# Where the hi/lo mask column for the split cumulative sums is initialised, and the setup semaphore counts around it

A Trainium2 kernel in raw Bass, reviewed for correctness before it was run.

## The reference

~~~python
import numpy as np
import jax
import jax.numpy as jnp
def _softmax(x, axis=-1):
    return jax.nn.softmax(x, axis=axis)
def _gelu(x):
    return jax.nn.gelu(x, approximate=True)
def _silu(x):
    return jax.nn.silu(x)
def _sigmoid(x):
    return jax.nn.sigmoid(x)
def _layernorm(x, axis=-1, eps=1e-05):
    m = jnp.mean(x, axis=axis, keepdims=True)
    v = jnp.var(x, axis=axis, keepdims=True)
    return (x - m) / jnp.sqrt(v + eps)
def _scatter_add(tgt, idx, src, axis=0):
    return tgt.at[idx].add(src)
def _segment_sum(src, seg, n):
    return jax.ops.segment_sum(src, seg, n)
kernel_name = 'mk_decoder_postln_d1_seqx_r8_23420b'
def setup_inputs(seed: int=0):
    np.random.seed(seed)
    _w = jnp.asarray
    def _rec_inputs():
        import jax
        import jax.numpy as jnp
        _rk = jax.random.key(seed)
        x = -7.109e-05 + 0.9999 * jax.random.normal(jax.random.fold_in(_rk, 1), (8, 128, 512), jnp.float32)
        _lenS = 128 - jax.random.randint(jax.random.fold_in(_rk, 7), (8,), 0, max(1, 128 // 4) + 1, jnp.int32)
        _lenS2 = 128 - jax.random.randint(jax.random.fold_in(_rk, 8), (8,), 0, max(1, 128 // 4) + 1, jnp.int32)
        _ctx_4096P = jax.random.normal(jax.random.fold_in(_rk, 11), (8, 16, 512), jnp.float32)
        _ctx_4096c = jax.random.dirichlet(jax.random.fold_in(_rk, 511), 0.3 * jnp.ones((16,), jnp.float32), (8, 128))
        _ctx_4096t = jnp.einsum('bsk,bkd->bsd', _ctx_4096c, _ctx_4096P)
        _ctx_4096t = _ctx_4096t * jax.lax.rsqrt(jnp.mean(jnp.square(_ctx_4096t)) + 1e-12) * 0.953939
        ctx_4096 = -0.00010331 + 0.999899 * (_ctx_4096t + 0.3 * jax.random.normal(jax.random.fold_in(_rk, 611), (8, 128, 512), jnp.float32))
        return (x, ctx_4096)
    x, ctx_4096 = _rec_inputs()
    def _L0_attn_setup():
        import jax, jax.numpy as jnp
        import numpy as np
        D_MODEL = 512
        D_XB = 128
        D_INNER = 512
        HEADDIM = 128
        DSTATE = 128
        NHEADS = D_INNER // HEADDIM
        DCONV = 4
        INTER = 1792
        EPS = 1e-05
        CHUNK = 128
        def rmsnorm(x, w):
            return x * jax.lax.rsqrt(jnp.mean(x * x, axis=-1, keepdims=True) + EPS) * w
        def silu(x):
            return x * jax.nn.sigmoid(x)
        def mamba2(x, w_in, conv_w, conv_b, A_log, D, dt_bias, w_out):
            B, L, _ = x.shape
            H, P, N = (NHEADS, HEADDIM, DSTATE)
            G = D_XB // P
            rep = H // G
            zxbcdt = x @ w_in.T
            z, xs, Bs, Cs, dt = jnp.split(zxbcdt, [D_INNER, D_INNER + D_XB, D_INNER + 2 * D_XB, 2 * D_INNER + 2 * D_XB], axis=-1)
            xBC = jnp.concatenate([xs, Bs, Cs], axis=-1)
            conv = jax.lax.conv_general_dilated(xBC.transpose(0, 2, 1), conv_w[:, None, :], (1,), [(DCONV - 1, 0)], feature_group_count=conv_w.shape[0])
            xBC = silu(conv.transpose(0, 2, 1) + conv_b)
            xs, Bs, Cs = jnp.split(xBC, [D_XB, 2 * D_XB], axis=-1)
            dt = jax.nn.softplus(dt + dt_bias)
            A = -jnp.exp(A_log)
            xh = jnp.repeat(xs.reshape(B, L, G, P), rep, axis=2)
            Bh = jnp.repeat(Bs.reshape(B, L, G, N), rep, axis=2)
            Ch = Cs.reshape(B, L, H, N)
            c, Q = (L // CHUNK, CHUNK)
            a = (dt * A).reshape(B, c, Q, H).transpose(0, 1, 3, 2)
            dtc = dt.reshape(B, c, Q, H).transpose(0, 1, 3, 2)
            Xc = xh.reshape(B, c, Q, H, P).transpose(0, 1, 3, 2, 4)
            Bc = Bh.reshape(B, c, Q, H, N).transpose(0, 1, 3, 2, 4)
            Cc = Ch.reshape(B, c, Q, H, N).transpose(0, 1, 3, 2, 4)
            cs = jnp.cumsum(a, axis=-1)
            tri = jnp.tril(jnp.ones((Q, Q), bool))
            Ldec = jnp.where(tri, jnp.exp(cs[..., :, None] - cs[..., None, :]), 0.0)
            Xdt = Xc * dtc[..., None]
            att = jnp.einsum('bchqn,bchkn->bchqk', Cc, Bc) * Ldec
            Yd = jnp.einsum('bchqk,bchkp->bchqp', att, Xdt)
            dec_end = jnp.exp(cs[..., -1:] - cs)
            states = jnp.einsum('bchq,bchqn,bchqp->bchpn', dec_end, Bc, Xdt)
            g = jnp.exp(cs[..., -1])
            def step(S, inp):
                gk, st = inp
                return (gk[:, :, None, None] * S + st, S)
            S0 = jnp.zeros((B, H, P, N), x.dtype)
            _, prev = jax.lax.scan(step, S0, (g.transpose(1, 0, 2), states.transpose(1, 0, 2, 3, 4)))
            prev = prev.transpose(1, 0, 2, 3, 4)
            Yo = jnp.einsum('bchqn,bchpn,bchq->bchqp', Cc, prev, jnp.exp(cs))
            Y = (Yd + Yo).transpose(0, 1, 3, 2, 4).reshape(B, L, H, P)
            Y = Y + D[:, None] * xh
            y = Y.reshape(B, L, D_INNER) * silu(z)
            return y @ w_out.T
        key = jax.random.key(seed)
        ks = jax.random.split(key, 10)
        B, L = (2, 256)
        proj_out = 2 * D_INNER + 2 * D_XB + NHEADS
        conv_dim = 2 * D_XB + D_INNER
        return {'hidden_states': jax.random.normal(ks[0], (B, L, D_MODEL), jnp.float32), 'w_in': jax.random.normal(ks[1], (proj_out, D_MODEL), jnp.float32) * 0.02, 'conv_w': jax.random.normal(ks[2], (conv_dim, DCONV), jnp.float32) * 0.1, 'conv_b': jnp.zeros((conv_dim,), jnp.float32), 'A_log': jnp.log(jnp.arange(1, NHEADS + 1, dtype=jnp.float32)), 'D': jnp.ones((NHEADS,), jnp.float32), 'dt_bias': jax.random.normal(ks[3], (NHEADS,), jnp.float32) * 0.1, 'w_out': jax.random.normal(ks[4], (D_MODEL, D_INNER), jnp.float32) * 0.02, 'ln1_w': jnp.ones((D_MODEL,), jnp.float32), 'ln2_w': jnp.ones((D_MODEL,), jnp.float32), 'gate_w': jax.random.normal(ks[5], (INTER, D_MODEL), jnp.float32) * 0.02, 'up_w': jax.random.normal(ks[6], (INTER, D_MODEL), jnp.float32) * 0.02, 'down_w': jax.random.normal(ks[7], (D_MODEL, INTER), jnp.float32) * 0.02}
    _L0_attn_all = _L0_attn_setup()
    _L0_attn_in = {k: v for k, v in _L0_attn_all.items() if k in ('w_in', 'conv_w', 'conv_b', 'A_log', 'D', 'dt_bias', 'w_out', 'ln1_w', 'ln2_w', 'gate_w', 'up_w', 'down_w')}
    del _L0_attn_all
    def _L0_xattn_setup():
        import jax, jax.numpy as jnp
        import numpy as np
        key = jax.random.key(seed)
        k1, k2 = jax.random.split(key)
        B, Lq, Lk, D = (16, 128, 256, 512)
        query = jax.random.normal(k1, (B, Lq, D), dtype=jnp.float32)
        key_t = jax.random.normal(k2, (B, Lk, D), dtype=jnp.float32)
        return {'query': query, 'key': key_t}
    _L0_xattn_all = _L0_xattn_setup()
    _L0_xattn_in = {k: v for k, v in _L0_xattn_all.items() if k in ()}
    del _L0_xattn_all
    def _L0_ffn_setup():
        import jax, jax.numpy as jnp
        import numpy as np
        NUM_EXPERTS = 4
        HIDDEN = 512
        RANK = 8
        ALPHA = 8.0
        SCALE = ALPHA / RANK
        key = jax.random.key(seed)
        ks = jax.random.split(key, 6)
        B, T, H, E, R = (4, 512, HIDDEN, NUM_EXPERTS, RANK)
        x = jax.random.normal(ks[0], (B, T, H), dtype=jnp.float32)
        W_up = jax.random.normal(ks[1], (H, H), dtype=jnp.float32) / np.sqrt(H)
        gate_w = jax.random.normal(ks[2], (E, H), dtype=jnp.float32) / np.sqrt(H)
        expert_bias = jnp.zeros((E,), dtype=jnp.float32)
        lora_A = jax.random.normal(ks[3], (E, R, H), dtype=jnp.float32) / np.sqrt(H)
        lora_B = jax.random.normal(ks[4], (E, H, R), dtype=jnp.float32) * 0.01
        return {'x': x, 'W_up': W_up, 'gate_w': gate_w, 'expert_bias': expert_bias, 'lora_A': lora_A, 'lora_B': lora_B}
    _L0_ffn_all = _L0_ffn_setup()
    _L0_ffn_in = {k: v for k, v in _L0_ffn_all.items() if k in ('W_up', 'gate_w', 'expert_bias', 'lora_A', 'lora_B')}
    del _L0_ffn_all
    return {'x': x, 'ctx_4096': ctx_4096, 'L0_attn_w_in': _L0_attn_in['w_in'], 'L0_attn_conv_w': _L0_attn_in['conv_w'], 'L0_attn_conv_b': _L0_attn_in['conv_b'], 'L0_attn_A_log': _L0_attn_in['A_log'], 'L0_attn_D': _L0_attn_in['D'], 'L0_attn_dt_bias': _L0_attn_in['dt_bias'], 'L0_attn_w_out': _L0_attn_in['w_out'], 'L0_attn_ln1_w': _L0_attn_in['ln1_w'], 'L0_attn_ln2_w': _L0_attn_in['ln2_w'], 'L0_attn_gate_w': _L0_attn_in['gate_w'], 'L0_attn_up_w': _L0_attn_in['up_w'], 'L0_attn_down_w': _L0_attn_in['down_w'], 'L0_ffn_W_up': _L0_ffn_in['W_up'], 'L0_ffn_gate_w': _L0_ffn_in['gate_w'], 'L0_ffn_expert_bias': _L0_ffn_in['expert_bias'], 'L0_ffn_lora_A': _L0_ffn_in['lora_A'], 'L0_ffn_lora_B': _L0_ffn_in['lora_B']}
def reference(x, ctx_4096, L0_attn_w_in, L0_attn_conv_w, L0_attn_conv_b, L0_attn_A_log, L0_attn_D, L0_attn_dt_bias, L0_attn_w_out, L0_attn_ln1_w, L0_attn_ln2_w, L0_attn_gate_w, L0_attn_up_w, L0_attn_down_w, L0_ffn_W_up, L0_ffn_gate_w, L0_ffn_expert_bias, L0_ffn_lora_A, L0_ffn_lora_B):
    import jax
    import jax.numpy as jnp
    def _L0_attn_ref(hidden_states, w_in, conv_w, conv_b, A_log, D, dt_bias, w_out, ln1_w, ln2_w, gate_w, up_w, down_w):
        import jax, jax.numpy as jnp
        import numpy as np
        D_MODEL = 512
        D_XB = 128
        D_INNER = 512
        HEADDIM = 128
        DSTATE = 128
        NHEADS = D_INNER // HEADDIM
        DCONV = 4
        INTER = 1792
        EPS = 1e-05
        CHUNK = 128
        def rmsnorm(x, w):
            return x * jax.lax.rsqrt(jnp.mean(x * x, axis=-1, keepdims=True) + EPS) * w
        def silu(x):
            return x * jax.nn.sigmoid(x)
        def mamba2(x, w_in, conv_w, conv_b, A_log, D, dt_bias, w_out):
            B, L, _ = x.shape
            H, P, N = (NHEADS, HEADDIM, DSTATE)
            G = D_XB // P
            rep = H // G
            zxbcdt = x @ w_in.T
            z, xs, Bs, Cs, dt = jnp.split(zxbcdt, [D_INNER, D_INNER + D_XB, D_INNER + 2 * D_XB, 2 * D_INNER + 2 * D_XB], axis=-1)
            xBC = jnp.concatenate([xs, Bs, Cs], axis=-1)
            conv = jax.lax.conv_general_dilated(xBC.transpose(0, 2, 1), conv_w[:, None, :], (1,), [(DCONV - 1, 0)], feature_group_count=conv_w.shape[0])
            xBC = silu(conv.transpose(0, 2, 1) + conv_b)
            xs, Bs, Cs = jnp.split(xBC, [D_XB, 2 * D_XB], axis=-1)
            dt = jax.nn.softplus(dt + dt_bias)
            A = -jnp.exp(A_log)
            xh = jnp.repeat(xs.reshape(B, L, G, P), rep, axis=2)
            Bh = jnp.repeat(Bs.reshape(B, L, G, N), rep, axis=2)
            Ch = Cs.reshape(B, L, H, N)
            c, Q = (L // CHUNK, CHUNK)
            a = (dt * A).reshape(B, c, Q, H).transpose(0, 1, 3, 2)
            dtc = dt.reshape(B, c, Q, H).transpose(0, 1, 3, 2)
            Xc = xh.reshape(B, c, Q, H, P).transpose(0, 1, 3, 2, 4)
            Bc = Bh.reshape(B, c, Q, H, N).transpose(0, 1, 3, 2, 4)
            Cc = Ch.reshape(B, c, Q, H, N).transpose(0, 1, 3, 2, 4)
            cs = jnp.cumsum(a, axis=-1)
            tri = jnp.tril(jnp.ones((Q, Q), bool))
            Ldec = jnp.where(tri, jnp.exp(cs[..., :, None] - cs[..., None, :]), 0.0)
            Xdt = Xc * dtc[..., None]
            att = jnp.einsum('bchqn,bchkn->bchqk', Cc, Bc) * Ldec
            Yd = jnp.einsum('bchqk,bchkp->bchqp', att, Xdt)
            dec_end = jnp.exp(cs[..., -1:] - cs)
            states = jnp.einsum('bchq,bchqn,bchqp->bchpn', dec_end, Bc, Xdt)
            g = jnp.exp(cs[..., -1])
            def step(S, inp):
                gk, st = inp
                return (gk[:, :, None, None] * S + st, S)
            S0 = jnp.zeros((B, H, P, N), x.dtype)
            _, prev = jax.lax.scan(step, S0, (g.transpose(1, 0, 2), states.transpose(1, 0, 2, 3, 4)))
            prev = prev.transpose(1, 0, 2, 3, 4)
            Yo = jnp.einsum('bchqn,bchpn,bchq->bchqp', Cc, prev, jnp.exp(cs))
            Y = (Yd + Yo).transpose(0, 1, 3, 2, 4).reshape(B, L, H, P)
            Y = Y + D[:, None] * xh
            y = Y.reshape(B, L, D_INNER) * silu(z)
            return y @ w_out.T
        res = hidden_states
        h = rmsnorm(hidden_states, ln1_w)
        h = res + mamba2(h, w_in, conv_w, conv_b, A_log, D, dt_bias, w_out)
        res = h
        h2 = rmsnorm(h, ln2_w)
        mlp = silu(h2 @ gate_w.T) * (h2 @ up_w.T) @ down_w.T
        return res + mlp
    def _L0_xattn_ref(query, key):
        import jax, jax.numpy as jnp
        import numpy as np
        a = jnp.einsum('bqd,bkd->bqk', query, key)
        e = jax.nn.softmax(a, axis=-1)
        c = jnp.einsum('bqk,bkd->bqd', e, key)
        return c
    def _L0_ffn_ref(x, W_up, gate_w, expert_bias, lora_A, lora_B):
        import jax, jax.numpy as jnp
        import numpy as np
        NUM_EXPERTS = 4
        HIDDEN = 512
        RANK = 8
        ALPHA = 8.0
        SCALE = ALPHA / RANK
        B, T, H = x.shape
        E = gate_w.shape[0]
        x_flat = x.reshape(-1, H)
        logits = x_flat @ gate_w.T + expert_bias
        top1 = jnp.argmax(logits, axis=-1)
        one_hot = jax.nn.one_hot(top1, E, dtype=x_flat.dtype)
        base_out = jnp.einsum('bth,oh->bto', x, W_up)
        z = jnp.einsum('nh,erh->ner', x_flat, lora_A)
        d = jnp.einsum('ner,ehr->neh', z, lora_B) * SCALE
        delta = jnp.einsum('neh,ne->nh', d, one_hot)
        return base_out + delta.reshape(B, T, H)
    x = _layernorm(x + _L0_attn_ref(x, L0_attn_w_in, L0_attn_conv_w, L0_attn_conv_b, L0_attn_A_log, L0_attn_D, L0_attn_dt_bias, L0_attn_w_out, L0_attn_ln1_w, L0_attn_ln2_w, L0_attn_gate_w, L0_attn_up_w, L0_attn_down_w), axis=-1)
    x = _layernorm(x + _L0_xattn_ref(x, ctx_4096), axis=-1)
    x = _layernorm(x + _L0_ffn_ref(x, L0_ffn_W_up, L0_ffn_gate_w, L0_ffn_expert_bias, L0_ffn_lora_A, L0_ffn_lora_B), axis=-1)
    return x
_drawn_inputs = setup_inputs
def setup_inputs(seed=0):
    import zlib
    import numpy as np
    out = dict(_drawn_inputs(seed))
    spreads = {'L0_attn_conv_b': (0.0, 0.621),
     'L0_attn_D': (1.0, 0.6),
     'L0_attn_ln1_w': (1.0, 0.6),
     'L0_attn_ln2_w': (1.0, 0.6),
     'L0_ffn_expert_bias': (0.0, 0.8)}
    factors = {'L0_attn_w_in': 4.526,
     'L0_attn_conv_w': 4.262,
     'L0_attn_A_log': 8.0,
     'L0_attn_dt_bias': 8.0,
     'L0_attn_w_out': 3.241,
     'L0_ffn_gate_w': 3.382,
     'L0_ffn_lora_A': 2.972,
     'L0_ffn_lora_B': 2.912,
     'L0_attn_gate_w': 8.0,
     'L0_attn_up_w': 8.0,
     'L0_attn_down_w': 8.0}
    for name, (base, spread) in spreads.items():
        noise = np.random.default_rng([zlib.crc32(name.encode()), seed]).standard_normal(out[name].shape)
        drawn = base * np.exp(spread * noise) if base else spread * noise
        out[name] = jnp.asarray(drawn.astype(out[name].dtype))
    for name, factor in factors.items():
        out[name] = (out[name] * factor).astype(out[name].dtype)
    return out
~~~

## The kernel before

This version failed with a data race:

~~~text
RaceCondition: Serialization hazard (Pool instruction with Q7 core 2 writing SBUF partitions 32-47 then Pool instruction with Q7 core 0 writing SBUF partitions 32-47): the earlier instruction is Pool instruction #8 and engine Pool is only synchronized with Pool instructions through #6 when the current instruction issues; two Q7 cores both reading, or both writing, the same 16 SBUF partitions at the same time can corrupt data and hang the Pool engine (seen on trn2 hardware). Make the Pool engine wait for the earlier instruction's completion before it issues the current one.
Earlier instruction:
I-170 :  PL TensorScalarAffineSelect out=[dt.float32@ident_set:[[128, 128], [1, 128]]] in=[R[Pool_val_1065353216_171], dt.float32@ident_set:[[128, 128], [1, 128]]] base=0 pattern=[[-1, 128]] channel_multiplier=1 compare_op=AluOpType.not_equal fill_value=nan  update:S[pool_setup]++1
Current instruction:
I-173 :  PL Memset out=[dt.float32@small_set+791:[[24, 4], [1, 1]]] mode=Const constant=3212836864  update:S[pool_setup]++1
~~~

Parts that the change does not touch are left out, as marked.

~~~python
from contextlib import ExitStack
import concourse.bass as bass
from concourse import mybir
F32 = mybir.dt.float32
F32R = mybir.dt.float32r
BF16 = mybir.dt.bfloat16
ALU = mybir.AluOpType
ACT = mybir.ActivationFunctionType
AX = mybir.AxisListType
LN_EXP = "natural_log_exp_and_others"
P = 128
D = 512
DC = D // P
B = 8
L = 128
TOK = B * L
HALF = TOK // 2
HB = B // 2
H = 4
INTER = 1792
NM = INTER // P
E = 4
RANK = 8
EPS = 1e-5
FUTURE = 1e30
G = 32
HG = G + H
CH = 1024
N_IN = 11
N_CONV = 6
IN_CHUNKS = (N_IN + 1) // 2
OUT_CHUNK = IN_CHUNKS
GU_CHUNK = OUT_CHUNK + 2
LOOP_CHUNK = GU_CHUNK + 2
RAW = 3
SEGS = ((0, 8), (8, 10), (10, 12), (12, 14))
END_SEGS = ((0, 8), (8, 9), (9, 10), (10, 11), (11, 14))
IN_ORDER = ((0, 0), (1, 0), (0, 1), (1, 1)) + tuple((m, hf) for m in range(2, N_IN) for hf in range(2))
N_CONST = 11
def raw_slot(n):
    return (n - LOOP_CHUNK) % RAW
def build(nc, x, ctx, ctxT, wstream, conv_w, conv_b, a_log, d_skip, dt_bias, ln1_w, ln2_w,
          gate_lora, expert_bias, lora_b, out):
    es = ExitStack()
    with es:
        def sb(name, shape, dt=F32):
            return es.enter_context(nc.sbuf_tensor(name, shape, dt))
        def sem(name):
            return es.enter_context(nc.semaphore(name))
# ... lines 50 to 68 left out
        dec = big[:, 10752:11776].rearrange("p (b h q) -> p b h q", b=2, h=H)
        negcs = big[0:HG, 11776:12800]
        xb = big[:, 13312:13312 + 2 * (P + HG)].rearrange("p (b n) -> p b n", b=2)
        csS = wdS[0:HG, 0, 4096:5120].rearrange("p (b h q) -> p b h q", b=2, h=H)
        csHi = wdS[0:HG, 1, 4096:5120]
        onesR = wdS[0:HG, 0, 5120:5248]
        spare = big[:, 12800:13312].bitcast(BF16)
        sq_out = spare[:, 0:D]
# ... lines 77 to 81 left out
        acc = tmp[:, 1024:2048].rearrange("p (b n) -> p b n", b=2)
        dt_row = tmp[0:HG, 2048:3072]
        sel = tmp[0:HG, 3072:3584].rearrange("p (h q) -> p h q", h=H)
        u1 = tmp[:, 0:512]
        u2 = tmp[:, 512:1536].rearrange("p (b n) -> p b n", b=2)
# ... lines 87 to 97 left out
        identb = sb("identb", [P, P], BF16)
        ones = sb("ones", [HG, P])
        small = sb("small", [P, 24])
        epsc = small[:, 0:1]
# ... lines 102 to 104 left out
        dsk = small[:, 5:5 + H]
        dtb = small[0:HG, 2:3]
        alog = small[0:HG, 3:4]
        expa = small[0:HG, 4:5]
        minus_lo = small[0:HG, 23:24]
        ga = sb("ga", [P, DC, E + E * RANK])
        zmT = sb("zmT", [3 * E * RANK, P], F32R)
# ... lines 112 to 120 left out
        bank = [es.enter_context(nc.psum_tensor(f"bank{i}", [P, D], F32)) for i in range(8)]
# ... lines 122 to 126 left out
        stored = sem("stored")
        pool_setup = sem("pool_setup")
        zm_clear = sem("zm_clear")
        vec_setup = sem("vec_setup")
# ... lines 131 to 139 left out
        dt_ok, a_ok, cs_ok = sem("dt_ok"), sem("a_ok"), sem("cs_ok")
        cs_hi, cs_split, cs_row, cs_spread = sem("cs_hi"), sem("cs_split"), sem("cs_row"), sem("cs_spread")
        cv_init, cv_tap, cv_done = sem("cv_init"), sem("cv_tap"), sem("cv_done")
        s1_done, xb_ok, dec_exp = sem("s1_done"), sem("xb_ok"), sem("dec_exp")
        att_ok, attd_ok, y_ps, y_gated = sem("att_ok"), sem("attd_ok"), sem("y_ps"), sem("y_gated")
        y_hi, y_lo = sem("y_hi"), sem("y_lo")
        op_done, h_ok, hx_ok = sem("op_done"), sem("h_ok"), sem("hx_ok")
        sq2, lr2, rs2, hn2 = sem("sq2"), sem("lr2"), sem("rs2"), sem("hn2")
        h2_ps, h2_hi, h2_lo = sem("h2_ps"), sem("h2_hi"), sem("h2_lo")
        gu_done, sg_ok, hid_ok = sem("gu_done"), sem("sg_ok"), sem("hid_ok")
        lb_ok = sem("lb_ok")
        hid_hi, hid_lo, down_ps = sem("hid_hi"), sem("hid_lo"), sem("down_ps")
        ln_u, ln_st, ln_mv, ln_log, ln_rs, ln_out = (
            [sem(f"ln{i}_{what}") for i in (1, 2, 3)] for what in ("u", "st", "mv", "log", "rs", "out"))
        q_ps, q_ok, sc_ps, mx_ok, ex_ok = sem("q_ps"), sem("q_ok"), sem("sc_ps"), sem("mx_ok"), sem("ex_ok")
        rinv_ok, exT_ps, exT_ok, pv_ps = sem("rinv_ok"), sem("exT_ps"), sem("exT_ok"), sem("pv_ps")
        x2_ps, x2_ok, x2_hi, x2_lo = sem("x2_ps"), sem("x2_ok"), sem("x2_hi"), sem("x2_lo")
        route_ps, lg_step, z_step, zm_ok = sem("route_ps"), sem("lg_step"), sem("z_step"), sem("zm_ok")
        zmT_ps, zmT_ok, ffn_ps = sem("zmT_ps"), sem("zmT_ok"), sem("ffn_ps")
        block = es.enter_context(nc.Block())
        def tok(b):
            return bass.ts(b, L)
        def token_cols(t, part):
            return colsT[:, t // HB, part, :, bass.ts(t % HB, P)]
        def half(hf):
            return bass.ts(hf, HALF)
        def blocks(ap):
            return ap.rearrange("p (c q) -> p c q", c=DC)
        def context(t):
            return (big[:, bass.ds(t * (NM * P), D)], big[:, bass.ds(t * (NM * P) + D, D)])
        @block.sync
        def _(sp):
            def load_chunk(n):
                sp.dma_start(raw[:, raw_slot(n), :], wstream[n]).then_inc(raw_in[raw_slot(n)], 16)
            for t in range(2):
                sp.dma_start(rows[:, t, :], x[t]).then_inc(x_in[t], 16)
            sp.dma_start(ln1r, ln1_w.partition_broadcast(P)).then_inc(ln1_in, 16)
            for t in range(2, HB):
                sp.dma_start(rows[:, t, :], x[t]).then_inc(x_in[t], 16)
            load_chunk(0)
            for dst, src in ((alog[:, :], a_log), (dtb[:, :], dt_bias), (cw[:, :, :], conv_w),
                             (cb[:, :], conv_b), (dsk[:, :], d_skip.partition_broadcast(P)),
                             (ln2r, ln2_w.partition_broadcast(P)), (ga[:, :, :], gate_lora),
                             *((lb[bass.ts(i, E * RANK), :], lora_b) for i in range(3)),
                             (eb[:, :], expert_bias.partition_broadcast(P))):
                sp.dma_start(dst, src).then_inc(const_in, 16)
            for t in range(HB, B):
                sp.dma_start(rows[:, t, :], x[t]).then_inc(x_in[t], 16)
            load_chunk(1)
            load_chunk(2)
            for n in range(RAW, LOOP_CHUNK):
                sp.wait_ge(w_lo, n - RAW + 1)
                load_chunk(n)
            for i in range(RAW):
                sp.wait_ge(w_lo, LOOP_CHUNK + i - RAW + 1)
                load_chunk(LOOP_CHUNK + i)
            with sp.Fori(1, NM // 2) as j:
                chunks = [sp.snap(3 * j + (LOOP_CHUNK + i)) for i in range(RAW)]
                for i in range(RAW):
                    if i == 0:
                        sp.wait_ge(w_lo, j + LOOP_CHUNK)
                    else:
                        sp.wait_ge(ring_lo, 2 * j + (i - 2))
                    sp.dma_start(raw[:, i, :], wstream[bass.ds(chunks[i], 1)]
                                 .rearrange("a p n -> (a p) n")).then_inc(raw_in[i], 16)
            for t in range(B):
                sp.wait_ge(hid_lo, t + 1)
                if t >= 2:
                    sp.wait_ge(ctx_in[t % 2], 32 * (t // 2))
                keyT, key = context(t)
                sp.dma_start(keyT, ctxT[t]).then_inc(ctx_in[t % 2], 16)
                sp.dma_start(key, ctx[t]).then_inc(ctx_in[t % 2], 16)
            sp.wait_ge(stored, 16 * B)
        @block.gpsimd
        def _(pool):
            pool.memset(ident[:, :], 0.0).then_inc(pool_setup, 1)
            pool.memset(minus_lo, 0.0).then_inc(pool_setup, 1)
            pool.wait_ge(pool_setup, 2)
            pool.affine_select(out=ident[:, :], in_=ident[:, :], compare_op=ALU.not_equal, fill=1.0,
                               base=0, pattern=[[-1, P]], channel_multiplier=1).then_inc(pool_setup, 1)
            pool.memset(minus_lo[G:HG, :], -1.0).then_inc(pool_setup, 1)
            pool.memset(future, 0.0).then_inc(pool_setup, 1)
            pool.wait_ge(pool_setup, 5)
            pool.tensor_copy(identb[:, :], ident[:, :]).then_inc(pool_setup, 1)
            pool.affine_select(out=future, in_=future, compare_op=ALU.is_ge, fill=FUTURE, base=0,
                               pattern=[[0, H], [1, L]], channel_multiplier=-1).then_inc(pool_setup, 1)
            for e in range(E):
                mm = pool.memset(codes[:, e:e + 1], float(E - e))
            mm.then_inc(pool_setup, 1)
            def lo_part(n, dst, hi):
                pool.wait_ge(w_hi, n + 1)
                pool.tensor_tensor(dst, raw[:, raw_slot(n), :], hi.bitcast(F32), ALU.subtract).then_inc(w_lo, 1)
            for n in range(IN_CHUNKS):
                lo_part(n, ringS[:, n % 2, 1, :], ringS[:, n % 2, 0, :])
                if n == 0:
                    pool.wait_ge(const_in, 16 * N_CONST)
                    pool.tensor_copy(lbS[:, :], lb[:, :]).then_inc(lb_ok, 1)
                    pool.wait_ge(lb_ok, 1)
                    third = slice(2 * E * RANK, 3 * E * RANK)
                    pool.tensor_tensor(lbS[third, :], lb[third, :], lbS[third, :].bitcast(F32), ALU.subtract) \
                        .then_inc(lb_ok, 1)
                    pool.wait_ge(lb_ok, 2)
            def skip(b):
                d = dec[:, b % 2, :, :]
                if b == 0:
                    pool.wait_ge(vec_setup, 2)
                pool.wait_ge(att_ok, H * (b + 1))
                pool.tensor_tensor(d, d, dI, ALU.add).then_inc(attd_ok, 1)
            def residual(b):
                pool.wait_ge(h_ok, b + 1)
                pool.tensor_tensor(rows[:, b, :], rows[:, b, :], acc[:, b % 2, :], ALU.add).then_inc(hx_ok, 1)
            def spread(b):
                pool.wait_ge(cs_split, b // HB + 1)
                if b == 0:
                    pool.wait_ge(vec_setup, 2)
                if b >= 2:
                    pool.wait_ge(s1_done, b - 1)
                pool.tensor_tensor(csS[:, b % 2, :, :], sel, negcs[:, tok(b)].unsqueeze(1).broadcast_to([HG, H, L]),
                                   ALU.mult).then_inc(cs_spread, 1)
            spread(0)
            spread(1)
            skip(0)
            spread(2)
            skip(1)
            for i in range(2):
                lo_part(OUT_CHUNK + i, wdS[:, 1, bass.ts(i, CH)], wdS[:, 0, bass.ts(i, CH)])
            for b in range(B + 1):
                if b + 2 < B:
                    skip(b + 2)
                if b + 3 < B:
                    spread(b + 3)
                if b >= 1:
                    residual(b - 1)
                if b == 4:
                    for i in range(2):
                        lo_part(GU_CHUNK + i, ringS[:, i, 1, :], ringS[:, i, 0, :])
            pool.memset(zm, 0.0).then_inc(zm_clear, 1)
            with pool.Fori(0, NM // 2) as j:
                pool.wait_ge(w_hi, 3 * j + (LOOP_CHUNK + 1))
                pool.tensor_tensor(wdS_t[:, bass.ds(j * CH + NM * D, CH)], raw[:, 0, :],
                                   wdS_t[:, bass.ds(j * CH, CH)].bitcast(F32), ALU.subtract).then_inc(w_lo, 1)
        N_DVE_IP = 2 + 2 * N_CONV
        IN_BANK = [2 + n % 6 if n <= N_DVE_IP else (7, 2, 3, 4)[(n - N_DVE_IP - 1) % 4] for n in range(2 * N_IN)]
        def conv_product(i):
            return IN_ORDER.index((1 + i // 2, i % 2))
        def three_pass(pe, ps, a_hi, a_lo, b_hi, b_lo, first, last):
            pe.matmul(ps, a_hi, b_lo, start=first, stop=False)
            pe.matmul(ps, a_hi, b_hi, start=False, stop=False)
            return pe.matmul(ps, a_lo, b_hi, start=False, stop=last)
        @block.tensor
        def _(pe):
            def turn_h(t):
                pe.wait_ge(hn1, t + 1)
                if t >= 2:
                    pe.wait_ge(hT_lo, t - 1)
                for c in range(DC):
                    mm = pe.transpose(bank[t % 2][:, bass.ts(c, P)], hn[:, t % 2, bass.ts(c, P)], ident[:, :])
                mm.then_inc(hT_ps, 1)
            def in_proj(n, parts=1, part=0):
# ... lines 299 to 302 left out
                for before in range(n - 1, -1, -1):
                    if IN_BANK[before] == IN_BANK[n]:
                        if before < N_DVE_IP:
                            pe.wait_ge(ip_used, before + 1)
                        else:
                            pe.wait_ge(z_done, before - N_DVE_IP + 1)
                        break
                w = ringS[:, (m // 2) % 2, :, bass.ts(m % 2, D)]
                q = bass.ts(part, width)
                for c in range(DC):
                    mm = three_pass(pe, bank[IN_BANK[n]][:, bass.ts(part, width)], w[:, 0, bass.ts(c, P)],
                                    w[:, 1, bass.ts(c, P)], colsT[:, hf, 0, c, q], colsT[:, hf, 1, c, q],
                                    c == 0, c == DC - 1)
                if part == parts - 1:
                    mm.then_inc(ip_done, 1)
            def scores_of(b):
                if b >= 2:
                    pe.wait_ge(dec_exp, H * (b - 1))
                pe.matmul(bank[b % 2][:, :], identb[:, :], future, start=True, stop=False)
                pe.wait_ge(cs_spread, b + 1)
                pe.matmul(bank[b % 2][:, :], onesR, csS[:, b % 2, :, :], start=False, stop=True)
                pe.wait_ge(cv_done, 2 * N_CONV - 1 + b // HB)
                if b == 0:
                    pe.wait_ge(ip_used, N_DVE_IP)
                else:
                    pe.wait_ge(xb_ok, b)
                pe.transpose(bank[5][:, 0:P], xT[:, tok(b)], ident[:, :])
                pe.wait_ge(cs_row, b // HB + 1)
                pe.transpose(bank[5][:, P:P + HG], dt_row[:, tok(b)], ident[0:HG, 0:HG])
                if b >= 1:
                    pe.wait_ge(att_ok, H * b)
                pe.matmul(bank[6][:, :], bT[:, tok(b)], cT[:, :, tok(b)], start=True, stop=True).then_inc(s1_done, 1)
            def y_of(b):
                pe.wait_ge(attd_ok, b + 1)
                pe.wait_ge(xb_ok, b + 1)
                if b >= 1:
                    pe.wait_ge(y_gated, b)
                else:
                    pe.wait_ge(z_done, 6)
                pe.matmul(bank[7][:, :], xb[:, b % 2, 0:P], dec[:, b % 2, :, :], start=True, stop=True) \
                    .then_inc(y_ps, 1)
            def out_proj(b):
                if b == 0:
                    pe.wait_ge(w_lo, OUT_CHUNK + 2)
                    pe.wait_ge(z_done, 2 * H)
                pe.wait_ge(y_lo, b + 1)
                if b >= 2:
                    pe.wait_ge(h_ok, b - 1)
                for c in range(DC):
                    mm = three_pass(pe, bank[2 + b % 2][:, :],
                                    token_cols(b, 0)[:, c, :], token_cols(b, 1)[:, c, :],
                                    wdS[:, 0, bass.ts(c, D)], wdS[:, 1, bass.ts(c, D)], c == 0, c == DC - 1)
                mm.then_inc(op_done, 1)
            def turn_h2(b, bk):
                pe.wait_ge(hn2, b + 1)
                if b >= 1:
                    pe.wait_ge(h2_lo, b if bk == 4 else B - 2)
                for c in range(DC):
                    mm = pe.transpose(bank[bk][:, bass.ts(c, P)], acc[:, b % 2, bass.ts(c, P)], ident[:, :])
                mm.then_inc(h2_ps, 1)
            def gate_up(par, hf, parts=(0, 1)):
                for g in parts:
                    for c in range(DC):
                        col = g * D + c * P
                        mm = three_pass(pe, bank[4 * par + 2 * hf + g][:, :],
                                        ringS[:, par, 0, col:col + P], ringS[:, par, 1, col:col + P],
                                        colsT[:, hf, 0, c, :], colsT[:, hf, 1, c, :], c == 0, c == DC - 1)
                if g == 1:
                    mm.then_inc(gu_done, 1)
            def keep_warm(count, bk, weights, values):
                for _ in range(count):
                    pe.matmul(bank[bk][:, :], weights, values, start=True, stop=True)
            zeros = (7, idle[:, 0, 0:P], idle)
            WARM = (4, 4, 2, 2, 2)
            pe.wait_ge(idle_ok, 1)
            keep_warm(12, *zeros)
            pe.wait_ge(pool_setup, 8)
            turn_h(0)
            turn_h(1)
            keep_warm(WARM[0], *zeros)
            turn_h(2)
            keep_warm(WARM[1], *zeros)
            in_proj(0, 2, 0)
            turn_h(3)
            in_proj(1, 2, 0)
            keep_warm(WARM[2], *zeros)
            in_proj(0, 2, 1)
            turn_h(4)
            in_proj(1, 2, 1)
            turn_h(5)
            keep_warm(WARM[3], *zeros)
            turn_h(6)
            in_proj(2, 2, 0)
            turn_h(7)
            in_proj(3, 2, 0)
            keep_warm(WARM[4], *zeros)
            in_proj(2, 2, 1)
            in_proj(3, 2, 1)
            scores_after = {N_DVE_IP + 3: 0, N_DVE_IP + 5: 1}
            for n in range(4, 2 * N_IN):
                in_proj(n)
                if n in scores_after:
                    scores_of(scores_after[n])
            for b in range(B + 1):
                if b < B:
                    y_of(b)
                if 3 <= b < B - 2:
                    scores_of(b + 2)
                if b == B - 1:
                    pe.wait_ge(w_lo, LOOP_CHUNK)
                    pe.wait_ge(h2_lo, HB)
                    gate_up(0, 0, (0,))
                if b == B:
                    gate_up(0, 0, (1,))
                if b >= 3:
                    turn_h2(b - 3, 4)
                if b >= 1:
                    out_proj(b - 1)
                if b < 3:
                    scores_of(b + 2)
            pe.wait_ge(h2_lo, B - 2)
            gate_up(1, 0, (0,))
            turn_h2(B - 2, 6)
            turn_h2(B - 1, 7)
            gate_up(1, 0, (1,))
            pe.wait_ge(h2_lo, B)
            gate_up(0, 1)
            gate_up(1, 1)
            with pe.Fori(1, NM // 2) as j:
                for hf in range(2):
                    for par in range(2):
                        if hf == 0:
                            pe.wait_ge(ring_lo, 2 * j + (par - 1))
                        pe.wait_ge(hid_ok, 4 * j + (2 * hf + par - 3))
                        gate_up(par, hf)
            def down(t, par, seg, first_use, segs=SEGS):
                k0, k1 = segs[seg]
                if k0 == 0:
                    pe.wait_ge(hid_lo, t + 1)
                    if not first_use:
                        pe.wait_ge(ln_u[0], t - 1)
                for k in range(k0, k1):
                    mm = three_pass(pe, bank[par][:, :], hidS[:, par, 0, bass.ts(k, P)],
                                    hidS[:, par, 1, bass.ts(k, P)], wdS[:, 0, bass.ts(k, D)],
                                    wdS[:, 1, bass.ts(k, D)], k == 0, k == NM - 1)
                if k1 == NM:
                    mm.then_inc(down_ps, 1)
            def turn_x1(t):
                pe.wait_ge(ln_out[0], t + 1)
                for c in range(DC):
                    mm = pe.transpose(bank[2][:, bass.ts(c, P)], u1[:, bass.ts(c, P)], ident[:, :])
                mm.then_inc(q_ps, 1)
            def attend(t, par):
# ... lines 456 to 562 left out
        def _(act):
# ... lines 564 to 591 left out
            def softplus(hf):
# ... lines 593 to 595 left out
                act.wait_ge(sp_exp, hf + 1)
                act.activation(v, v, ACT.Ln, bias=onec[0:HG, :]).then_inc(sp_ln, 1)
            def conv_last_tap(i):
                m, n = i // 2, conv_product(i)
# ... lines 600 to 615 left out
            def decay(b):
                act.wait_ge(s1_done, b + 1)
                if b >= 2:
                    act.wait_ge(y_ps, b - 1)
                act.activation(xb[:, b % 2, :], bank[5][:, 0:P + HG], ACT.Copy).then_inc(xb_ok, 1)
                act.wait_ge(xb_ok, b + 1)
                for h in range(H):
# ... lines 623 to 718 left out
                act.activation(lrs[:, k:k + 1], mv[:, k, 1:2], ACT.Ln, bias=epsc[:, :]).then_inc(ln_log[i], 1)
                act.wait_ge(ln_log[i], t + 1)
                act.activation(lrs[:, k:k + 1], lrs[:, k:k + 1], ACT.Exp, scale=-0.5).then_inc(ln_rs[i], 1)
            def store(t, u=u3):
                act.wait_ge(ln_out[2], t + 1)
                act.dma_start(out[bass.ds(t, 1)].rearrange("a p n -> (a p) n"), u).then_inc(stored, 16)
            def copy_q(t):
                act.wait_ge(q_ps, t + 1)
                act.activation(qT, bank[2][:, :], ACT.Copy).then_inc(q_ok, 1)
            def copy_x2(t):
                act.wait_ge(x2_ps, t + 1)
                act.activation(x2T, bank[3][:, :], ACT.Copy).then_inc(x2_ok, 1)
            def exp_scores(t):
                act.wait_ge(mx_ok, t + 1)
                act.activation(ex, bank[4][:, 0:P], ACT.Exp, bias=sm[:, 0:1], accum_out=sm[:, 1:2]) \
                    .then_inc(ex_ok, 1)
                act.wait_ge(exT_ps, t + 1)
                act.activation(exT, bank[4][:, P:2 * P], ACT.Copy).then_inc(exT_ok, 1)
            def copy_z(t):
                act.wait_ge(zmT_ps, t + 1)
                act.activation(zmT[:, :], bank[7][0:3 * E * RANK, P:2 * P], ACT.Copy).then_inc(zmT_ok, 1)
            def tail(t, par, a=True, f=True, g=True, split=True, first_split=False):
                if a:
                    rstd(0, t - 1)
                if g:
                    rstd(2, t - 3)
                if split:
                    split_hid(t + 1, 1 - par, first_split)
                if a:
                    copy_q(t - 1)
                if f:
                    copy_x2(t - 2)
                if g:
                    store(t - 3)
                if a:
                    exp_scores(t - 1)
                if f:
                    copy_z(t - 2)
                if a:
                    rstd(1, t - 1)
            act.preload_act_table_set(LN_EXP)
            act.wait_ge(hid_ok, 2 * NM)
            tail(0, 0, a=False, f=False, g=False, first_split=True)
            tail(1, 1, f=False, g=False)
            tail(2, 0, g=False)
            with act.Fori(1, B // 2 - 1) as j:
                tail(2 * j + 1, 1)
                tail(2 * j + 2, 0)
            last = B - 1
            rstd(0, last - 1)
            rstd(2, last - 3)
            copy_q(last - 1)
            copy_x2(last - 2)
            store(last - 3)
            exp_scores(last - 1)
            rstd(1, last - 1)
            rstd(0, last)
            copy_x2(last - 1)
            copy_q(last)
            copy_z(last - 2)
            exp_scores(last)
            rstd(1, last)
            copy_x2(last)
            copy_z(last - 1)
            rstd(2, last - 2)
            store(last - 2)
            copy_z(last)
            rstd(2, last - 1)
            rstd(2, last, slot=0)
            store(last - 1, u1)
            store(last, u_last)
        @block.vector
        def _(v):
            v.memset(epsc[:, :], EPS)
            v.memset(idle, 0.0).then_inc(idle_ok, 1)
            v.memset(ones[:, :], 1.0)
            v.memset(onec[:, :], 1.0).then_inc(vec_setup, 1)
            def norm1(t):
                v.wait_ge(rs1, t + 1)
                if t == 0:
                    v.wait_ge(ln1_in, 16)
                if t >= 2:
                    v.wait_ge(hT_ps, t - 1)
                v.scalar_tensor_tensor(out=hn[:, t % 2, :], in0=rows[:, t, :], scalar=rst[:, 0, t:t + 1],
                                       in1=ln1r, op0=ALU.mult, op1=ALU.mult).then_inc(hn1, 1)
            def low(t, src, hi_ready, done):
                v.wait_ge(hi_ready, t + 1)
                v.tensor_tensor(token_cols(t, 1), blocks(src), token_cols(t, 0).bitcast(F32),
                                ALU.subtract).then_inc(done, 1)
            def low1(t):
                low(t, bank[t % 2][:, :], hT_hi, hT_lo)
            for t0 in (0, HB):
                norm1(t0)
                for t in range(t0 + 1, t0 + HB):
                    norm1(t)
                    low1(t - 1)
                low1(t0 + HB - 1)
            def softplus_in(hf):
                n = IN_ORDER.index((0, hf))
                dst, n_ps = negcs[:, half(hf)], bank[IN_BANK[n]][0:HG, :]
                v.wait_ge(ip_done, n + 1)
                if hf == 0:
                    v.wait_ge(const_in, 16 * N_CONST)
                v.tensor_scalar(dt_row[:, half(hf)], n_ps, dtb[:, 0:1], 0.0, ALU.add, ALU.max).then_inc(sp_step, 1)
                v.tensor_scalar(dst, n_ps, dtb[:, 0:1], None, ALU.add).then_inc(sp_step, 1)
                v.wait_ge(sp_step, 3 * hf + 2)
                v.scalar_tensor_tensor(out=dst, in0=dst, scalar=-1.0, in1=dst, op0=ALU.mult, op1=ALU.min) \
                    .then_inc(sp_step, 1)
                v.sem_inc(ip_used, 1)
            def time_steps(hf):
                h_ = half(hf)
                v.wait_ge(sp_ln, hf + 1)
                v.tensor_tensor(dt_row[:, h_], dt_row[:, h_], negcs[:, h_], ALU.add).then_inc(dt_ok, 1)
                v.wait_ge(dt_ok, hf + 1)
                v.wait_ge(expa_ok, 1)
                v.tensor_scalar(negcs[:, h_], dt_row[:, h_], expa[:, 0:1], None, ALU.mult).then_inc(a_ok, 1)
                v.wait_ge(a_ok, hf + 1)
                for b in range(HB * hf, HB * (hf + 1)):
                    v.tensor_tensor_scan(negcs[:, tok(b)], ones[:, :], negcs[:, tok(b)], 0.0,
                                         ALU.mult, ALU.add).then_inc(cs_ok, 1)
                v.wait_ge(cs_ok, HB * (hf + 1))
                v.tensor_copy(csHi[:, h_], negcs[:, h_]).then_inc(cs_hi, 1)
                v.tensor_copy(dt_row[G:HG, h_], negcs[G:HG, h_]).then_inc(cs_row, 1)
                v.wait_ge(cs_hi, hf + 1)
                v.wait_ge(cs_row, hf + 1)
                v.scalar_tensor_tensor(out=negcs[:, h_], in0=csHi[:, h_].bitcast(F32), scalar=minus_lo, in1=negcs[:, h_],
                                       op0=ALU.mult, op1=ALU.add).then_inc(cs_split, 1)
            def conv_taps(i):
                m = i // 2
                src = bank[IN_BANK[conv_product(i)]][:, :].rearrange("p (b q) -> p b q", b=HB)
                dst = acc[:, i % 2, :].rearrange("p (b q) -> p b q", b=HB)
                v.wait_ge(cv_init, i + 1)
                for s in range(1, 4):
                    if s > 1:
                        v.wait_ge(cv_tap, 3 * i + s - 1)
                    v.scalar_tensor_tensor(out=dst[:, :, s:L], in0=src[:, :, 0:L - s],
                                           scalar=cw[:, m, 3 - s:4 - s], in1=dst[:, :, s:L],
                                           op0=ALU.mult, op1=ALU.add).then_inc(cv_tap, 1)
                v.wait_ge(cv_tap, 3 * i + 3)
                v.sem_inc(ip_used, 1)
            softplus_in(0)
            conv_taps(0)
            softplus_in(1)
            conv_taps(1)
            for i in range(2, 2 * N_CONV):
                conv_taps(i)
            time_steps(0)
            v.wait_ge(pool_setup, 8)
            v.tensor_copy(onesR, ones[:, :])
            for rows_ in (slice(0, G), slice(G, HG)):
                at = rows_.start
                v.tensor_copy(sel[rows_, :, :], ident[rows_, at:at + H].unsqueeze(2)
                              .broadcast_to([rows_.stop - at, H, L]))
            for h in range(H):
                mm = v.tensor_scalar(dI[:, h, :], ident[:, :], dsk[:, h:h + 1], None, ALU.mult)
            mm.then_inc(vec_setup, 1)
            time_steps(1)
            def att(b):
                v.wait_ge(dec_exp, H * (b + 1))
                for h in range(H):
                    v.scalar_tensor_tensor(out=dec[:, b % 2, h, :], in0=bank[6][:, bass.ts(h, L)],
                                           scalar=xb[:, b % 2, P + h:P + h + 1],
                                           in1=dec[:, b % 2, h, :], op0=ALU.mult, op1=ALU.mult).then_inc(att_ok, 1)
            def gate_y(b):
                v.wait_ge(y_ps, b + 1)
                if b == 0:
                    v.wait_ge(z_done, 2 * H)
                v.tensor_tensor(blocks(hn[:, b % 2, :]), blocks(bank[7][:, :]), szT[:, :, tok(b)], ALU.mult) \
                    .then_inc(y_gated, 1)
            def add_h(b):
                v.wait_ge(op_done, b + 1)
                if b >= 2:
                    v.wait_ge(h2_ps, b - 1)
                v.tensor_tensor(acc[:, b % 2, :], bank[2 + b % 2][:, :], rows[:, b, :], ALU.add).then_inc(h_ok, 1)
            def norm2(b):
                v.wait_ge(rs2, b + 1)
                v.wait_ge(hx_ok, b + 1)
                v.scalar_tensor_tensor(out=acc[:, b % 2, :], in0=acc[:, b % 2, :], scalar=rst[:, 1, b:b + 1],
                                       in1=ln2r, op0=ALU.mult, op1=ALU.mult).then_inc(hn2, 1)
            att(0)
            att(1)
            for b in range(B + 1):
                if b < B:
                    gate_y(b)
                    low(b, hn[:, b % 2, :], y_hi, y_lo)
                if b >= 3:
                    low(b - 3, bank[4][:, :], h2_hi, h2_lo)
                if b >= 2:
                    norm2(b - 2)
                if b + 2 < B:
                    att(b + 2)
                if b >= 1:
                    add_h(b - 1)
            norm2(B - 1)
            low(B - 2, bank[6][:, :], h2_hi, h2_lo)
            low(B - 1, bank[7][:, :], h2_hi, h2_lo)
            def hidden(n, m, par, hf):
                dst = hid[:, HB * hf:HB * (hf + 1), bass.ds(m * P, P)]
                v.wait_ge(sg_ok, n + 1)
                v.tensor_tensor(dst, blocks(hn[:, par, :]), blocks(bank[4 * par + 2 * hf + 1][:, :]), ALU.mult) \
                    .then_inc(hid_ok, 1)
            def ring_low(j, par):
                v.wait_ge(w_hi, 3 * j + (LOOP_CHUNK + par + 2))
                v.tensor_tensor(ringS[:, par, 1, :], raw[:, par + 1, :], ringS[:, par, 0, :].bitcast(F32),
                                ALU.subtract).then_inc(ring_lo, 1)
            def pair(j, last=False):
                hidden(4 * j, 2 * j, 0, 0)
                hidden(4 * j + 1, 2 * j + 1, 1, 0)
                if last:
                    v.wait_ge(hid_hi, 1)
                    v.tensor_tensor(hidS[:, 0, 1, :], big[:, 0:NM * P], hidS[:, 0, 0, :].bitcast(F32),
                                    ALU.subtract).then_inc(hid_lo, 1)
                hidden(4 * j + 2, 2 * j, 0, 1)
                ring_low(j, 0)
                hidden(4 * j + 3, 2 * j + 1, 1, 1)
            with v.Fori(0, NM // 2 - 1) as j:
                pair(j)
                ring_low(j, 1)
            pair(NM // 2 - 1, last=True)
            ring_low(NM // 2 - 1, 1)
            def split_hid(t, par):
                v.wait_ge(hid_hi, t + 1)
                v.tensor_tensor(hidS[:, par, 1, :], big[:, bass.ds(t * (NM * P), NM * P)],
                                hidS[:, par, 0, :].bitcast(F32), ALU.subtract).then_inc(hid_lo, 1)
# ... lines 943 to 1065 left out
def kernel(**inputs):
# ... lines 1067 to 1074 left out
    dt_block = np.zeros((D, P), w_inT.dtype)
    dt_block[:, 0:H] = dt_block[:, G:HG] = w_inT[:, 2 * inner + 2 * P:]
    in_blocks = stationary(np.concatenate([dt_block, w_inT[:, inner:2 * inner + 2 * P], w_inT[:, 0:inner],
                                           np.zeros((D, P), w_inT.dtype)], axis=1))
# ... lines 1079 to 1100 left out
    def two_groups(a):
        return np.concatenate([a, np.zeros(G - H, a.dtype), a]).reshape(HG, 1)
    for name in ("a_log", "dt_bias"):
        ins[name] = two_groups(ins[name])
    nc = bacc.Bacc("TRN2", target_bir_lowering=False, num_devices=1)
    arrays, args = {}, []
    for name, a in ins.items():
        arrays[name] = np.ascontiguousarray(a)
        args.append(nc.dram_tensor(name, a.shape, F32, kind="ExternalInput").ap())
    args.append(nc.dram_tensor("out", (B, L, D), F32, kind="ExternalOutput").ap())
# ... lines 1111 to 1114 left out
~~~

## The change

The decay matmul runs in float32r, with the cumulative sums held in two partition groups: rows 0-3 carry the rounded high part and rows 32-35 the remainder. The column `minus_lo` (0 in the first group, -1 in the second) produces that split in one `scalar_tensor_tensor`. The change fills this column with two VectorE memsets on disjoint partition ranges, so GpSimd no longer runs an instruction that starts at partition 32 during setup. `pool_setup` now ends at 6, and its waits are renumbered to match.

~~~diff
--- before.py
+++ after.py
@@ -212,15 +212,13 @@
             sp.wait_ge(stored, 16 * B)
         @block.gpsimd
         def _(pool):
             pool.memset(ident[:, :], 0.0).then_inc(pool_setup, 1)
-            pool.memset(minus_lo, 0.0).then_inc(pool_setup, 1)
-            pool.wait_ge(pool_setup, 2)
+            pool.wait_ge(pool_setup, 1)
             pool.affine_select(out=ident[:, :], in_=ident[:, :], compare_op=ALU.not_equal, fill=1.0,
                                base=0, pattern=[[-1, P]], channel_multiplier=1).then_inc(pool_setup, 1)
-            pool.memset(minus_lo[G:HG, :], -1.0).then_inc(pool_setup, 1)
             pool.memset(future, 0.0).then_inc(pool_setup, 1)
-            pool.wait_ge(pool_setup, 5)
+            pool.wait_ge(pool_setup, 3)
             pool.tensor_copy(identb[:, :], ident[:, :]).then_inc(pool_setup, 1)
             pool.affine_select(out=future, in_=future, compare_op=ALU.is_ge, fill=FUTURE, base=0,
                                pattern=[[0, H], [1, L]], channel_multiplier=-1).then_inc(pool_setup, 1)
             for e in range(E):
@@ -375,9 +373,9 @@
             zeros = (7, idle[:, 0, 0:P], idle)
             WARM = (4, 4, 2, 2, 2)
             pe.wait_ge(idle_ok, 1)
             keep_warm(12, *zeros)
-            pe.wait_ge(pool_setup, 8)
+            pe.wait_ge(pool_setup, 6)
             turn_h(0)
             turn_h(1)
             keep_warm(WARM[0], *zeros)
             turn_h(2)
@@ -791,8 +789,10 @@
         def _(v):
             v.memset(epsc[:, :], EPS)
             v.memset(idle, 0.0).then_inc(idle_ok, 1)
             v.memset(ones[:, :], 1.0)
+            v.memset(minus_lo[0:G, :], 0.0)
+            v.memset(minus_lo[G:HG, :], -1.0)
             v.memset(onec[:, :], 1.0).then_inc(vec_setup, 1)
             def norm1(t):
                 v.wait_ge(rs1, t + 1)
                 if t == 0:
@@ -862,9 +862,9 @@
             conv_taps(1)
             for i in range(2, 2 * N_CONV):
                 conv_taps(i)
             time_steps(0)
-            v.wait_ge(pool_setup, 8)
+            v.wait_ge(pool_setup, 6)
             v.tensor_copy(onesR, ones[:, :])
             for rows_ in (slice(0, G), slice(G, HG)):
                 at = rows_.start
                 v.tensor_copy(sel[rows_, :, :], ident[rows_, at:at + H].unsqueeze(2)
~~~

## The check

The check is the build for the chip, then a run in the instruction-level simulator with its race detector on. The run must end, and the outputs must be finite and agree with the reference within bounds. The ways it can end:

A. it passes
B. a data race: two accesses to the same memory (SBUF, PSUM or DRAM) that nothing orders, a PSUM bank conflict among them
C. a semaphore race: a wait that different increments can meet, or an increment or clear that is not ordered with a wait and can change what the wait sees
D. deadlock or hang: instructions wait on each other for ever, whether the build finds the cycle, the simulator stops, or the run times out
E. NaN or inf turns up in an output or on the way
F. wrong values: finite, but they differ from the reference by more than the check allows
G. a read of memory that was never written or still holds another tile's data, or an access out of bounds
H. the build refuses the kernel: no space, an operand or instruction that the hardware rules do not allow, or a check of the builder such as low-precision accumulation
I. the chip stops the program with an error

## The review, before the run

**Reported hazard.** The old `minus_lo[G:HG, :]` memset started at partition 32, so Q7 core 0 wrote partitions that core 2 had just written for `ident`. Both Pool memsets of `minus_lo` are gone. The setup instructions left on Pool take their partitions from 0, so each core stays on its own rows.

One later Pool instruction in the shown code still starts elsewhere. `lbS[third, :]` covers partitions 64-95, which cores 0 and 1 serve. `pool.wait_ge(lb_ok, 1)` stands before it and `pool.wait_ge(lb_ok, 2)` after it, so the full-height instructions on either side are closed off. `spread` uses 36 rows from partition 0, which is cores 0-2 on their own rows. `skip`, `residual` and `lo_part` start at 0.

**`pool_setup` counts.**
- The increments are: `ident` memset 1, `affine_select` on `ident` 2, `future` memset 3, `identb` copy 4, `affine_select` on `future` 5, last `codes` memset 6.
- `wait_ge(pool_setup, 1)` covers the `ident` memset.
- `wait_ge(pool_setup, 3)` covers `ident` and `future`; only three increments exist before it, so no other increment can meet it.
- The shown PE and Vector waits are both 6, the final total. A wait of 8 left in an omitted part would hang. The routing code is on Vector, behind the shown wait, so it has no need of another.

**`minus_lo` on Vector.**
- The memsets write rows 0-31 and 32-35 of column 23 with no overlap; together they cover all 36 rows of `small[0:HG, 23:24]`.
- The only shown reader is `scalar=minus_lo` in `time_steps`, on the same engine.
- A DVE read-after-write needs a wait or an explicit drain. Before that read come `wait_ge(cs_ok, ...)`, `cs_hi` and `cs_row`, all raised by later Vector instructions, so the memsets are complete.
- `vec_setup` still reaches 1 on `onec` and 2 on the last `dI`.
- The DMAs into `small` shown here target other columns. A memset has no inputs, so the rule on inputs in different quadrants does not apply.

**Split path, unreached by the failing run.**
- `cs_hi`, `cs_row` and `cs_split` each rise once per half and are awaited at `hf + 1`.
- `dt_row[G:HG]` receives the full sum before `negcs` is overwritten, because `wait_ge(cs_row, hf + 1)` precedes the split.
- `csS` has two slots. `spread(b)` for b >= 2 waits `s1_done >= b - 1`, so the matmul of b-2 has read its slot.
- `onesR` and `sel` precede `vec_setup` 2, which Pool awaits before its first `spread`; PE then awaits `cs_spread`.
- Pool, Vector and PE orders for b = 0..8 were traced: `scores_of(b+2)` needs `spread(b+2)`, issued one trip earlier, and `skip(b+2)` needs `att(b+2)` of the same trip. No cycle was found.

**Uninitialised data.** Rows 4-31 of `negcs` come from zero columns of `dt_block` and zero padding in `two_groups`. They are finite, and `sel` zeroes them.

**Numerics.** `A_log` is scaled by 8, so the last head has A near 4^8 = 65536 and sums can reach about 1e7, where one fp32 ulp is 1. The diagonal of the decay must be exp(0). It is exact if the float32r high and low parts together keep all 24 bits: then hi + lo equals the value that the fp32 transpose puts in `xb`. If float32r kept one bit fewer, the diagonal would be off by a visible factor. This is the least trusted place. The factor of 0 in group one leaves `negcs` whole, and the write into `csS` rounds it just as `csHi` is rounded, so the halves are consistent.

**Other counts.** `const_in` has 7 + 3 + 1 = 11 DMAs, matching `N_CONST`. The `ctx_in`, `stored` and `sp_step` waits match their increments.

The earlier run stopped during setup, so the omitted attention and routing parts remain untested by it. Nothing visible there depends on this change.

Chances: A 75%, B 7%, C 2%, D 4%, E 2%, F 6%, G 2%, H 1%, I 1%.

Forecast: A

## The result

The version passed the check.

## Why

**The failing pair is gone.** The earlier run names the pair. The later instruction is a Pool `Memset` at `small_set+791` with pattern `[[24, 4], [1, 1]]`. Since 791 is 32 · 24 + 23, this is row 32, column 23, which is `pool.memset(minus_lo[G:HG, :], -1.0)`.

The tool puts core 0 on partitions 32-47 for it, and core 2 on the same partitions for the `affine_select` on `ident`. Cores are thus counted from the instruction's first partition, and nothing made Pool wait between the two. The memory written differed; the conflict was over the partitions.

After the change the remaining setup instructions slice no partitions in the printed code. With operands that start at partition 0 (the definitions of `codes` and `future` are left out), a given core keeps its own 16 rows from one instruction to the next. `lbS[third, :]` starts at partition 64, and `pool.wait_ge(lb_ok, 1)` before it and `pool.wait_ge(lb_ok, 2)` after it fence it. Without either wait it would have the shape of the reported pair (not run).

**One engine owns the column.** Both fills are now on Vector, over rows 0-31 and 32-35, without overlap. Had only the -1 fill moved, Pool's `pool.memset(minus_lo, 0.0)` would still have covered rows 32-35 with nothing ordering it against Vector (not run).

The reader visible above is `scalar=minus_lo` in `time_steps`, also on Vector. `v.wait_ge(cs_hi, hf + 1)` and `v.wait_ge(cs_row, hf + 1)` stand before it, and Vector instructions later than the fills raise both. All 36 rows are written, so the read of the scalar meets no memory that was never written.

**The counts were moved together.** `pool_setup` used to end at 8 and now ends at 6:
- `ident` memset: 1
- `affine_select` on `ident`: 2
- `future` memset: 3
- `identb` copy: 4
- `affine_select` on `future`: 5
- last `codes` memset: 6

Pool's own waits are 1 and 3, each equal to what Pool has issued by then. PE and Vector wait for 6. Any old number left in place would have hung: Pool waiting for 2 after one increment, or for 5 after three, or PE or Vector waiting for 8 when the total is 6 (not run).

**The split gives the right numbers.** With 0, group one keeps the whole sum in `negcs` and the write into `csS` rounds it. With -1, group two keeps the sum minus `csHi`. `onesR` adds the two groups. If both groups held 0, the matmul would add the rounded sum twice (not run).

The review's doubt was large sums, up to about 1e7, against a diagonal that must be exp(0). The outputs agreed with the reference within bounds, so the two parts carry enough bits for this check in the simulator.

**Not settled.** The earlier run stopped in setup, so it says nothing about the rest of the kernel. The pass covers all of it as a whole, but does not show how much margin the numerics have. No run tells whether fencing the old Pool memset with waits would also have passed. It would have needed one on each side, because `pool.memset(future, 0.0)` follows it.

## On a chip

No chip run is shown. The width to which the chip rounds float32r, on which the high/low split rests, is stated by nothing shown, so agreement there is open. The Trainium skill's "ScalarE: Activation LUTs" page also reports measured `exp` errors of up to 165 ULP, and nothing shown says that the simulator reproduces them.

## The review in hindsight

The forecast was right. Two steps decided it. The review tied the reported hazard to an instruction whose first partition is not 0, then looked for others of that kind and found `lbS[third, :]` with a wait on each side. It also recounted `pool_setup` from 1 to 6 against every wait visible above.

It closed the new Vector accesses with lines of code: disjoint rows, one engine, and `cs_hi` and `cs_row` awaited before the read.

It also noted that the earlier run had stopped in setup, and so walked the split path and the Pool, Vector and PE order as code that had not yet been tested. Its least trusted place, the float32r precision of sums near 1e7, could not be closed from the code; the run closed it for the simulator, within the bounds of the check. No real flaw shows in the steps that carried the forecast.

## What to carry to other kernels

On GpSimd, check the first partition of consecutive instructions as well as their memory. As the tool message shows, an instruction that starts at partition 32 puts core 0 on rows that core 2 serves in a full-height one, and where both read or both write those rows a completion wait or an explicit drain is needed between the two, whichever comes first, even when the bytes differ. When a fill moves to another engine, move every write of that region with it or order the ones left behind against it, and check that a wait or an explicit drain that covers the completion of the fill precedes the read, on whichever engine reads. When an increment is removed, recount the semaphore and check the number in every wait on it, on all engines.
